# A change to a kernel

A Trainium2 kernel in raw Bass. Each change is traced through the code before it is run; then its result is given, and at the end why.

## The inputs

From the reference program:

~~~python
kernel_name = 'mk_adj_preln_d4_adj_r2_3e9f16'
~~~

The reference program's inputs, by name, type and shape:

~~~text
x: float32 [128, 128, 256]
adj: int32 [128, 128]
L0_gnn_W_heads: float32 [4, 256, 256]
L0_gnn_a_heads: float32 [4, 512]
L0_gnn_W_out: float32 [1024, 256]
L0_gnn_a_out: float32 [512]
L0_gnn_w1: float32 [256, 256]
L0_gnn_b1: float32 [256]
L0_gnn_w2: float32 [256, 256]
L0_gnn_b2: float32 [256]
L0_gnn_ln_gamma: float32 [256]
L0_gnn_ln_beta: float32 [256]
L1_gnn_Wq: float32 [256, 256]
L1_gnn_bq: float32 [256]
L1_gnn_Wk: float32 [256, 256]
L1_gnn_bk: float32 [256]
L1_gnn_Wv: float32 [256, 256]
L1_gnn_bv: float32 [256]
L1_gnn_Wo: float32 [256, 256]
L1_gnn_bo: float32 [256]
L2_gnn_W: float32 [256, 512]
L2_gnn_b: float32 [256]
L3_gnn_W: float32 [256, 128]
L3_gnn_a: float32 [2, 128, 1]
~~~

## The kernel

This version passes the check below. Parts that the changes do not touch are left out, as marked.

~~~python
import concourse.bass as bass
from concourse import mybir
from contextlib import ExitStack
ALU = mybir.AluOpType
ACT = mybir.ActivationFunctionType
AX = mybir.AxisListType
F32 = mybir.dt.float32
BF16 = mybir.dt.bfloat16
F32R = mybir.dt.float32r
I32 = mybir.dt.int32
EPS = 1e-5
MASKED = -1e11
SLOPE_L0 = 0.01
SLOPE_L3 = 0.2
HEADS_L1 = 8
# ... lines 16 to 35 stand in the diff
A_max A_exp A_recip A_norm A_pT A_attn
# ... lines 37 to 43 stand in the diff
E_stats3 E_moments3 E_var3 E_rstd3 E_z3 E_zT3 E_hT3 E_h E_hc E_fhi E_frest E_fmid E_fcopy E_fT E_fTc E_s E_slope E_leaky E_max E_exp E_recip E_pT E_attn
E_o E_left E_right
""".split()
def gnn_stack(nc, x, adj, w_heads, a_heads, w_out, a_out, w1, b1, w2, b2, gamma, beta,
              wqT, bq, wkT, bk, wvT, bv, woT, bo, wijT, b_l2, w_l3, a_l3, out):
    GRAPHS, N, D = x.shape
    P = 128
    assert N == P and D == 2 * P
    K = D // P
    H0 = w_heads.shape[0]
    HD = H0 * D
    KH = HD // P
    DH = D // HEADS_L1
    HPC = P // DH
    F3 = w_l3.shape[1]
    SCALE = float(DH) ** -0.5
    with ExitStack() as ctx:
        def sb(name, shape, dt=F32):
            return ctx.enter_context(nc.sbuf_tensor(name, shape, dt))
        def ps(name, shape):
            return ctx.enter_context(nc.psum_tensor(name, shape, F32))
        def sem(name):
            return ctx.enter_context(nc.semaphore(name))
        ident = sb("ident", [P, P])
# ... lines 68 to 74 stand in the diff
        mask = sb("mask", [P, P], BF16)
        deg = sb("deg", [P, 1])
        minus_half = sb("minus_half", [P, 1])
        eps = sb("eps", [P, 1])
        zeros = sb("zeros", [P, 2 * H0])
        wh_w = sb("wh_w", [P, K, H0, D])
        wa_w = sb("wa_w", [P, K, P])
        a0_b = sb("a0_b", [P, H0, 2 * D])
        wout_w = sb("wout_w", [P, KH, D + 2])
        aout_b = sb("aout_b", [P, 2 * D])
        w1_w = sb("w1_w", [P, K, D])
        w2_w = sb("w2_w", [P, K, D])
# ... lines 87 to 92 left out
        wv_w = sb("wv_w", [P, K, D])
        wo_w = sb("wo_w", [P, K, D])
        bq_c = sb("bq_c", [P, K])
        bk_c = sb("bk_c", [P, K])
        bv_b = sb("bv_b", [P, D])
        bo_b = sb("bo_b", [P, D])
        wij_w = sb("wij_w", [P, K, 2 * D])
        bl2_b = sb("bl2_b", [P, D])
        w3_w = sb("w3_w", [P, K, F3 + 2])
        a3_b = sb("a3_b", [P, 2 * F3])
        deg_bl2 = sb("deg_bl2", [P, D])
        products = sb("products", [P, D])
        def high_low(name, shape):
            return sb(name + "_high", shape, F32R), sb(name + "_low", shape, F32R)
# ... lines 107 to 112 stand in the diff
        A_st, A_mv, A_ve, A_rs = sb("A_st", [P, 6]), sb("A_mv", [P, 2]), sb("A_ve", [P, 1]), sb("A_rs", [P, 1])
        A_z, A_hT = sb("A_z_t", [P, D]), sb("A_hT_t", [P, D])
        A_hl = high_low("A_hT", [P, D])
        A_f = sb("A_f_t", [P, 2 * H0])
        A_f3, A_frest = sb("A_f3", [P, 3 * 2 * H0], BF16), sb("A_frest_t", [P, 2 * H0])
        A_fT = sb("A_fT_t", [P, P], BF16)
        A_l = sb("A_l", [P, H0, P])
        A_m, A_sum, A_rec = sb("A_m", [P, H0]), sb("A_sum_t", [P, H0]), sb("A_rec", [P, H0])
        whs = sb("whs", [P, H0, D])
        attnT = sb("attnT", [P, H0, P])
        B_e = sb("B_e", [P, HD])
        B_hl = high_low("B_h", [P, HD])
        wh2 = sb("wh2", [P, D + 2])
        C_f3, C_frest, C_fT = sb("C_f3", [P, 3 * 2], BF16), sb("C_frest_t", [P, 2]), sb("C_fT_t", [P, P], BF16)
        C_l, C_aT = sb("C_l", [P, P]), sb("C_aT", [P, P])
        C_m, C_sum, C_rec = sb("C_m", [P, 1]), sb("C_sum", [P, 1]), sb("C_rec", [P, 1])
        C_e, C_h, C_hb, C_hT, C_hid = (sb(n, [P, D]) for n in ("C_e", "C_h_t", "C_hb_t", "C_hT_t", "C_hid_t"))
        C_hl = high_low("C_hid", [P, D])
        C_y, C_g = sb("C_y_t", [P, D]), sb("C_g_t", [P, D])
# ... lines 132 to 139 stand in the diff
        F_m, F_rec = sb("F_m", [P, HEADS_L1]), sb("F_rec", [P, HEADS_L1])
        F_o = sb("F_o_t", [P, D])
        F_hl = high_low("F_oT", [P, D])
        E_st, E_mv, E_ve, E_rs = sb("E_st", [P, 6]), sb("E_mv", [P, 2]), sb("E_ve", [P, 1]), sb("E_rs", [P, 1])
        E_z, E_hT = sb("E_z_t", [P, D]), sb("E_hT_t", [P, D])
        E_hl = high_low("E_h", [P, D])
        E_ahl = high_low("E_ah", [P, 2 * D])
        E_h = sb("E_h_t", [P, F3 + 2])
        E_f3, E_frest, E_fT = sb("E_f3", [P, 3 * 2], BF16), sb("E_frest_t", [P, 2]), sb("E_fT_t", [P, P], BF16)
        E_l, E_aT = sb("E_l", [P, P]), sb("E_aT", [P, P])
        E_m, E_sum, E_rec = sb("E_m_t", [P, 1]), sb("E_sum", [P, 1]), sb("E_rec", [P, 1])
        pA = ps("pA", [P, 2, 512])
        pB = ps("pB", [P, 2, 512])
        pC = ps("pC", [P, 512])
        pF = ps("pF", [P, 2, 512])
        pE = ps("pE", [P, 512])
        S = {name: sem(name) for name in STEP_SEMAPHORES}
        weights_loaded = sem("weights_loaded")
        zeroed = sem("zeroed")
        consts_built = sem("consts_built")
# ... lines 160 to 168 left out
        def done(eng, name, g):
            eng.wait_ge(S[name], g + 1)
        def done_apart(eng, name, g):
            eng.wait_ge(consts_built, BUILT)
            done(eng, name, g)
        def done_before(eng, name, g):
            if not (isinstance(g, int) and g == 0):
                eng.wait_ge(S[name], g)
# ... lines 177 to 192 left out
        small_loads = [
            (b1_c[:, :], b1),
            (bq_c[:, :], bq),
            (bk_c[:, :], bk),
# ... lines 197 to 202 left out
            (aout_b[:, :], a_out.partition_broadcast(P)),
            (a3_b[:, :], a_l3.rearrange("t f one -> (t f one)").partition_broadcast(P)),
            (a0_b[:, :, :].rearrange("p h d -> p (h d)"), a_heads.rearrange("h d -> (h d)").partition_broadcast(P)),
        ]
        loads = [(adj_i[:, :], adj)]
        loads += [(wh_w[:, c, :, :], w_heads[:, c * P:(c + 1) * P, :].rearrange("h p d -> p h d")) for c in range(K)]
        loads += [(wout_w[:, :, 0:D], w_out.rearrange("(k p) d -> p k d", p=P)),
# ... lines 210 to 217 stand in the diff
        def _(sp):
            for dst, src in loads:
                sp.dma_start(dst, src).then_inc(weights_loaded, 16)
            def load(g, freed):
                if freed:
                    sp.wait_ge(stored, 16 * (g - SLOTS + 1))
                if not (isinstance(g, int) and g == 0):
                    sp.wait_ge(x_loaded, 16 * g)
                sp.dma_start(slot(g), x[g]).then_inc(x_loaded, 16)
            def store(g):
                done(sp, "E_left", g)
                done(sp, "E_right", g)
# ... lines 230 to 234 left out
                load(g + SLOTS, freed=True)
            for g in range(GRAPHS - SLOTS, GRAPHS):
                sp.wait_ge(stored, 16 * g)
                store(g)
            sp.wait_ge(stored, 16 * GRAPHS)
        @block.gpsimd
        def _(pool):
# ... lines 242 to 248 stand in the diff
            for t in (A_fT, C_fT, E_fT):
                pool.memset(t[:, :], 0.0).then_inc(zeroed, 1)
            pool.memset(wa_w[:, :, :], 0.0).then_inc(zeroed, 1)
            pool.memset(D_v[:, :, :], 1.0).then_inc(zeroed, 1)
# ... lines 253 to 264 stand in the diff
                                       base=-part * logits, pattern=[[-1, logits], [0, P]], channel_multiplier=1)\
                        .then_inc(consts_built, 1)
                    built += 1
                    pool.wait_ge(consts_built, built)
            assert built == BUILT
            pool.wait_ge(weights_loaded, LOADED)
            def rstd(chain, suffix, mv, ve, rs):
                def step(g):
                    done(pool, chain + "_moments" + suffix, g)
                    pool.tensor_tensor(ve[:, :], mv[:, 1:2], eps[:, :], ALU.add).then_inc(S[chain + "_var" + suffix], 1)
# ... lines 275 to 278 left out
            def split_in_three(chain, after, f, f3, rest):
# ... lines 280 to 282 left out
                def step(g):
                    done(pool, after, g)
                    pool.tensor_tensor(f3[:, 0:n], f, zero, ALU.add).then_inc(signal("_fhi"), 1)
                    done(pool, chain + "_fhi", g)
                    pool.tensor_tensor(rest[:, :], f, f3[:, 0:n], ALU.subtract).then_inc(signal("_frest"), 1)
                    done(pool, chain + "_frest", g)
                    pool.tensor_tensor(f3[:, n:2 * n], rest[:, :], zero, ALU.add).then_inc(signal("_fmid"), 1)
# ... lines 290 to 293 left out
            def low_part(after, signal, hl, x, cols):
                def step(g):
                    done(pool, after, g)
                    pool.tensor_tensor(hl[1][:, cols], x[:, cols], hl[0][:, cols].bitcast(F32), ALU.subtract)\
                        .then_inc(S[signal], 1)
                return step
            def C_xb(g):
                done(pool, "A_z", g)
                pool.tensor_tensor(slot(g), slot(g), beta_b[:, :], ALU.add).then_inc(S["C_xb"], 1)
            def C_hb_step(g):
                done(pool, "C_h", g)
                pool.tensor_tensor(C_hb[:, :], C_h[:, :], b2_b[:, :], ALU.add).then_inc(S["C_hb"], 1)
            def D_xb(g):
                done(pool, "D_z", g)
                pool.tensor_tensor(slot(g), slot(g), bo_b[:, :], ALU.add).then_inc(S["D_xb"], 1)
            def E_xb(g):
                done(pool, "E_z", g)
                pool.tensor_tensor(slot(g), slot(g), deg_bl2[:, :], ALU.add).then_inc(S["E_xb"], 1)
            def E_right(g):
                done(pool, "E_hc", g)
                done(pool, "E_z3", g)
                right = xs[:, g % SLOTS, F3:D]
                pool.tensor_tensor(right, right, E_h[:, 0:F3], ALU.add).then_inc(S["E_right"], 1)
            rounds(pool, POOL_ORDER, {
                "A_rstd": rstd("A", "", A_mv, A_ve, A_rs), "C_rstd": rstd("C", "", C_mv, C_ve, C_rs),
                "D_rstd": rstd("D", "", D_mv, D_ve, D_rs), "E_rstd": rstd("E", "", E_mv, E_ve, E_rs),
                "E_rstd3": rstd("E", "3", E_mv, E_ve, E_rs),
                "A_fcopy": split_in_three("A", "A_fc", A_f[:, :], A_f3, A_frest),
                "C_fcopy": split_in_three("C", "B_whc", wh2[:, D:D + 2], C_f3, C_frest),
                "E_fcopy": split_in_three("E", "E_hc", E_h[:, F3:F3 + 2], E_f3, E_frest),
# ... lines 324 to 329 stand in the diff
        def _(act):
            for dst, src in small_loads:
                act.dma_start(dst, src).then_inc(weights_loaded, 16)
            act.wait_ge(weights_loaded, LOADED)
            act.wait_ge(bq_scaled, 1)
            def relu_copy(after, signal, dst, src):
                def step(g):
                    done(act, after, g)
                    act.activation(dst, src, ACT.Relu).then_inc(S[signal], 1)
                return step
            def copy(after, signal, dst, src):
                def step(g):
                    done(act, after, g)
                    act.activation(dst, src, ACT.Copy).then_inc(S[signal], 1)
                return step
            def A_whc_hi(g):
                done(act, "A_wh_hi", g)
                done_before(act, "B_o", g)
                act.activation(whs[:, 2:4, :].rearrange("p h d -> p (h d)"), pA[:, 1, :], ACT.Copy).then_inc(S["A_whc_hi"], 1)
            def A_whc_lo(g):
                done(act, "A_wh_lo", g)
                act.activation(whs[:, 0:2, :].rearrange("p h d -> p (h d)"), pA[:, 0, :], ACT.Copy).then_inc(S["A_whc_lo"], 1)
            def A_slope(g):
                done(act, "A_s", g)
                act.activation(A_l[:, :, :].rearrange("p h m -> p (h m)"), pA[:, 0, :], ACT.Copy, scale=SLOPE_L0)\
                   .then_inc(S["A_slope"], 1)
            def A_exp(g):
                done(act, "A_max", g)
                for h in range(H0):
                    last = act.activation(A_l[:, h, :], A_l[:, h, :], ACT.Exp, bias=A_m[:, h:h + 1],
                                          accum_out=A_sum[:, h:h + 1])
                last.then_inc(S["A_exp"], 1)
            def A_attn(g):
                done(act, "A_pT", g)
                done_before(act, "B_o", g)
                act.activation(attnT[:, :, :].rearrange("p h m -> p (h m)"), pA[:, 1, :], ACT.Copy).then_inc(S["A_attn"], 1)
            def B_exp(g):
# ... lines 367 to 370 left out
                act.activation(B_e[:, :], B_e[:, :], ACT.Exp, scale=-1.0).then_inc(S["B_exp"], 1)
            def B_whc(g):
                done(act, "B_wh", g)
                done_before(act, "C_o", g)
                act.activation(wh2[:, :], pB[:, 0, 0:D + 2], ACT.Copy).then_inc(S["B_whc"], 1)
            def slope(chain, dst, src, alpha):
                def step(g):
                    done(act, chain + "_s", g)
                    act.activation(dst, src, ACT.Copy, scale=alpha).then_inc(S[chain + "_slope"], 1)
                return step
            def exp_and_sum(chain, t, minus_max, total):
                def step(g):
                    done(act, chain + "_max", g)
                    act.activation(t[:, :], t[:, :], ACT.Exp, bias=minus_max[:, :], accum_out=total[:, :])\
                       .then_inc(S[chain + "_exp"], 1)
                return step
            def C_oexp(g):
                done(act, "C_o", g)
                done(act, "C_recip", g)
                act.activation(C_e[:, :], pC[:, 0:D], ACT.Exp, scale=C_rec[:, :]).then_inc(S["C_oexp"], 1)
            def C_hidc(g):
# ... lines 392 to 404 stand in the diff
                    last = act.activation(F_s[:, h, :], pF[:, h // HPC, (h % HPC) * P:(h % HPC + 1) * P], ACT.Exp,
                                          bias=F_m[:, h:h + 1])
                last.then_inc(S["F_exp"], 1)
            def E_hc(g):
                done(act, "E_h", g)
                done_before(act, "E_right", g)
                act.activation(E_h[:, :], pE[:, 0:F3 + 2], ACT.Copy).then_inc(S["E_hc"], 1)
            rounds(act, ACT_ORDER, {
                "A_hT": relu_copy("A_zT", "A_hT", A_hT[:, :], pA[:, 0, 0:D]),
                "A_whc_hi": A_whc_hi, "A_whc_lo": A_whc_lo, "A_slope": A_slope, "A_exp": A_exp, "A_attn": A_attn,
                "A_fc": copy("A_f", "A_fc", A_f[:, :], pA[:, 0, 0:2 * H0]),
                "A_high": copy("A_hT", "A_high", A_hl[0][:, :], A_hT[:, :]),
                "B_exp": B_exp, "B_high": copy("B_h", "B_high", B_hl[0][:, :], B_e[:, :]), "B_whc": B_whc,
                "C_slope": slope("C", C_l[:, :], pC[:, 0:P], SLOPE_L0),
                "C_exp": exp_and_sum("C", C_l, C_m, C_sum),
                "C_attn": copy("C_pT", "C_attn", C_aT[:, :], pC[:, P:2 * P]),
                "C_oexp": C_oexp,
# ... lines 422 to 428 stand in the diff
                "E_high": relu_copy("E_z", "E_high", E_hl[0][:, :], E_z[:, :]),
                "E_ahhigh": copy("E_ah", "E_ahhigh", E_ahl[0][:, :], pE[:, :]),
                "E_hT3": relu_copy("E_zT3", "E_hT3", E_hT[:, :], pE[:, D:2 * D]),
                "E_hc": E_hc,
                "E_slope": slope("E", E_l[:, :], pE[:, 384:512], SLOPE_L3),
                "E_exp": exp_and_sum("E", E_l, E_m, E_sum),
                "E_attn": copy("E_pT", "E_attn", E_aT[:, :], pE[:, 256:384]),
            })
        @block.vector
        def _(dve):
            dve.wait_ge(weights_loaded, LOADED)
            dve.wait_ge(consts_built, BUILT)
            dve.tensor_copy(adj_f[:, :], adj_i[:, :]).then_inc(adj_ready, 1)
            dve.wait_ge(adj_ready, 1)
            dve.tensor_reduce(deg[:, :], adj_f[:, :], AX.X, ALU.add).then_inc(dve_setup, 1)
            dve.tensor_scalar(products[:, 0:P], adj_f[:, :], 0.0, -1.0, ALU.is_gt, ALU.add).then_inc(deg_ready, 1)
            dve.wait_ge(deg_ready, 1)
            dve.tensor_scalar(mask[:, :], products[:, 0:P], -MASKED, None, ALU.mult).then_inc(dve_setup, 1)
            dve.tensor_copy(ident_bf[:, :], ident[:, :]).then_inc(dve_setup, 1)
            dve.tensor_scalar(bq_c[:, :], bq_c[:, :], SCALE, None, ALU.mult).then_inc(bq_scaled, 1)
            dve.wait_ge(dve_setup, 3)
            dve.tensor_scalar(deg_bl2[:, :], bl2_b[:, :], deg[:, 0:1], None, ALU.mult).then_inc(dve_setup, 1)
            dve.tensor_scalar(adj_deg[:, P:2 * P], ident[:, :], deg[:, 0:1], None, ALU.mult).then_inc(dve_setup, 1)
            count = 5
            dots = [(wh_w[:, c, h, :], a0_b[:, h, t * D:(t + 1) * D], wa_w[:, c, t * H0 + h:t * H0 + h + 1])
                    for c in range(K) for h in range(H0) for t in range(2)]
            dots += [(wout_w[:, c, 0:D], aout_b[:, t * D:(t + 1) * D], wout_w[:, c, D + t:D + t + 1])
                     for c in range(KH) for t in range(2)]
            dots += [(w3_w[:, c, 0:F3], a3_b[:, t * F3:(t + 1) * F3], w3_w[:, c, F3 + t:F3 + t + 1])
                     for c in range(K) for t in range(2)]
            for w, a, dot in dots:
                dve.tensor_tensor_reduce(products[:, 0:a.shape[1]], w, a, 1.0, 0.0, ALU.mult, ALU.add, dot)\
                   .then_inc(dve_setup, 1)
                count += 1
                dve.wait_ge(dve_setup, count)
# ... lines 464 to 470 stand in the diff
                dve.tensor_copy(flat(high), flat(w)).then_inc(dve_setup, 1)
                count += 1
            dve.wait_ge(dve_setup, count)
            for w, (high, low) in splits:
                dve.tensor_tensor(flat(low), flat(w), flat(high).bitcast(F32), ALU.subtract).then_inc(dve_setup, 1)
                count += 1
            assert count == DVE_SETUP
            def stats(chain, suffix, x, st, after):
                def step(g):
                    dve.wait_ge(consts_built, BUILT)
# ... lines 481 to 488 left out
            def normalise(chain, suffix, z, mv, rs):
                def step(g):
                    done(dve, chain + "_rstd" + suffix, g)
                    dve.tensor_scalar(z[:, :], slot(g), mv[:, 0:1], rs[:, 0:1], ALU.subtract, ALU.mult)\
                       .then_inc(S[chain + "_z" + suffix], 1)
                return step
            def copy(after, signal, dst, src):
                def step(g):
                    done(dve, after, g)
                    dve.tensor_copy(dst, src).then_inc(S[signal], 1)
                return step
            def low_part(after, signal, hl, x, cols):
                def step(g):
                    done(dve, after, g)
                    dve.tensor_tensor(hl[1][:, cols], x[:, cols], hl[0][:, cols].bitcast(F32), ALU.subtract)\
                       .then_inc(S[signal], 1)
                return step
            def A_leaky(g):
                done(dve, "A_slope", g)
                flat = A_l[:, :, :].rearrange("p h m -> p (h m)")
                dve.tensor_tensor(flat, pA[:, 0, :], flat, ALU.max).then_inc(S["A_leaky"], 1)
            def A_max(g):
                done(dve, "A_leaky", g)
                dve.tensor_reduce(A_m[:, :], A_l[:, :, :], AX.X, ALU.max, negate=True).then_inc(S["A_max"], 1)
            def A_norm(g):
                done(dve, "A_recip", g)
                dve.tensor_tensor(A_l[:, :, :], A_l[:, :, :], A_rec[:, :].unsqueeze(2).to_broadcast([P, H0, P]), ALU.mult)\
                   .then_inc(S["A_norm"], 1)
            def B_h(g):
                done(dve, "B_exp", g)
                dve.scalar_tensor_tensor(out=B_e[:, :], in0=B_e[:, :], scalar=-1.0,
                                         in1=pB[:, :, :].rearrange("p b n -> p (b n)"),
                                         op0=ALU.add, op1=ALU.max).then_inc(S["B_h"], 1)
# ... lines 522 to 536 left out
            def C_min(g):
                done(dve, "C_oexp", g)
                dve.tensor_scalar(C_e[:, :], C_e[:, :], 1.0, -1.0, ALU.min, ALU.add).then_inc(S["C_min"], 1)
            def C_h_step(g):
                done(dve, "C_min", g)
                done_before(dve, "C_hb", g)
                dve.scalar_tensor_tensor(out=C_h[:, :], in0=pC[:, 0:D], scalar=C_rec[:, :], in1=C_e[:, :],
                                         op0=ALU.mult, op1=ALU.max).then_inc(S["C_h"], 1)
            def C_y_step(g):
                done(dve, "C_ffn", g)
                done(dve, "C_hb", g)
                dve.tensor_tensor(C_y[:, :], pC[:, D:2 * D], C_hb[:, :], ALU.add).then_inc(S["C_y"], 1)
            def C_g_step(g):
                done(dve, "C_moments", g)
                dve.scalar_tensor_tensor(out=C_g[:, :], in0=C_y[:, :], scalar=C_mv[:, 0:1], in1=gamma_b[:, :],
                                         op0=ALU.subtract, op1=ALU.mult).then_inc(S["C_g"], 1)
            def C_x1(g):
                done(dve, "C_g", g)
                done(dve, "C_rstd", g)
# ... lines 556 to 572 stand in the diff
                   .then_inc(S["D_vc"], 1)
            def F_max(g):
                done(dve, "F_s", g)
                s = pF[:, :, :].rearrange("p b (h n) -> p (b h) n", n=P)
                dve.tensor_reduce(F_m[:, :], s, AX.X, ALU.max, negate=True).then_inc(S["F_max"], 1)
            def F_recip(g):
                done(dve, "F_o", g)
                o = pF[:, :, :].rearrange("p b (h d) -> p (b h) d", d=P)
                dve.reciprocal(F_rec[:, :].unsqueeze(2), o[:, :, DH:DH + 1]).then_inc(S["F_recip"], 1)
            def F_on(g):
                done(dve, "F_recip", g)
                o = pF[:, :, :].rearrange("p b (h d) -> p (b h) d", d=P)
                dve.tensor_tensor(F_o[:, :].rearrange("p (h d) -> p h d", h=HEADS_L1), o[:, :, 0:DH],
                                  F_rec[:, :].unsqueeze(2).to_broadcast([P, HEADS_L1, DH]), ALU.mult)\
                   .then_inc(S["F_on"], 1)
            def F_x2(g):
                done(dve, "F_out", g)
                done(dve, "D_xb", g)
                dve.tensor_tensor(slot(g), pF[:, 1, D:2 * D], slot(g), ALU.add).then_inc(S["F_x2"], 1)
            def E_low_step(g):
                done(dve, "E_high", g)
                dve.scalar_tensor_tensor(out=E_hl[1][:, :], in0=E_z[:, :], scalar=0.0, in1=E_hl[0][:, :].bitcast(F32),
                                         op0=ALU.max, op1=ALU.subtract).then_inc(S["E_low"], 1)
            def E_x3(g):
                done(dve, "E_m", g)
                done(dve, "E_xb", g)
                dve.tensor_tensor(slot(g), pE[:, 0:D], slot(g), ALU.add).then_inc(S["E_x3"], 1)
            def E_left(g):
                done(dve, "E_o", g)
                done(dve, "E_recip", g)
                left = xs[:, g % SLOTS, 0:F3]
                dve.scalar_tensor_tensor(out=left, in0=pE[:, 384:512], scalar=E_rec[:, :], in1=left,
                                         op0=ALU.mult, op1=ALU.add).then_inc(S["E_left"], 1)
            rounds(dve, DVE_ORDER, {
                "A_stats": stats("A", "", slot, A_st, lambda g: dve.wait_ge(x_loaded, 16 * (g + 1))),
                "A_moments": moments("A", "", A_st, A_mv), "A_z": normalise("A", "", A_z, A_mv, A_rs),
                "A_fTc": copy("A_fT", "A_fTc", A_fT[0:3 * 2 * H0, :], pA[0:3 * 2 * H0, 1, 0:P // 2].bitcast(BF16)),
                "A_leaky": A_leaky, "A_max": A_max, "A_recip": recip("A", A_rec, A_sum), "A_norm": A_norm,
                "B_h": B_h, "B_low": low_part("B_high", "B_low", B_hl, B_e, slice(0, HD // 2)),
                "C_fTc": copy("C_fT", "C_fTc", C_fT[0:6, :], pC[0:6, D:D + P // 2].bitcast(BF16)),
                "C_leaky": leaky("C", C_l, pC[:, 0:P]), "C_max": minus_max("C", C_m, C_l),
                "C_recip": recip("C", C_rec, C_sum), "C_min": C_min, "C_h": C_h_step, "C_y": C_y_step,
                "C_stats": stats("C", "", lambda g: C_y[:, :], C_st, lambda g: done(dve, "C_y", g)),
# ... lines 616 to 622 stand in the diff
                "E_low": E_low_step, "E_ahlow": low_part("E_ahhigh", "E_ahlow", E_ahl, pE, slice(0, 2 * D)),
                "E_x3": E_x3,
                "E_stats3": stats("E", "3", slot, E_st, lambda g: done(dve, "E_x3", g)),
                "E_moments3": moments("E", "3", E_st, E_mv), "E_z3": normalise("E", "3", E_z, E_mv, E_rs),
                "E_fTc": copy("E_fT", "E_fTc", E_fT[0:6, :], pE[0:6, 256:256 + P // 2].bitcast(BF16)),
                "E_leaky": leaky("E", E_l, pE[:, 384:512]), "E_max": minus_max("E", E_m, E_l),
                "E_recip": recip("E", E_rec, E_sum), "E_left": E_left,
            })
        @block.tensor
        def _(pe):
            pe.wait_ge(consts_built, BUILT)
# ... lines 634 to 636 left out
            pe.wait_ge(dve_setup, DVE_SETUP)
            def transposes(dst, src, n):
                for j in range(n):
                    last = pe.transpose(dst[:, j * P:(j + 1) * P], src[:, j * P:(j + 1) * P], ident[:, :])
                return last
            def add_mask(dst, heads):
                m = mask[:, :] if heads == 1 else mask[:, :].unsqueeze(1).to_broadcast([P, heads, P])
                pe.matmul(dst, ident_bf[:, :], m, start=True, stop=False)
            def project(dst, hT, w):
# ... lines 646 to 657 stand in the diff
                                            w_hl[0][:, k, :], w_hl[1][:, k, :]) for k in range(K)])
            def A_zT(g):
                done(pe, "A_z", g)
                done_before(pe, "A_attn", g)
                transposes(pA[:, 0, :], A_z, K).then_inc(S["A_zT"], 1)
            def A_f(g):
                done(pe, "A_hT", g)
                project(pA[:, 0, 0:P], A_hT, wa_w).then_inc(S["A_f"], 1)
            def A_wh_hi(g):
                done(pe, "A_low", g)
                wh = [w[:, :, 2:4, :].rearrange("p k h d -> p k (h d)") for w in wh_hl]
                split_project(pA[:, 1, :], A_hl, wh).then_inc(S["A_wh_hi"], 1)
            def A_wh_lo(g):
                done(pe, "A_fc", g)
                wh = [w[:, :, 0:2, :].rearrange("p k h d -> p k (h d)") for w in wh_hl]
                split_project(pA[:, 0, :], A_hl, wh).then_inc(S["A_wh_lo"], 1)
            def logits_transposed(dst, f3):
                n = f3.shape[1]
                return pe.transpose(dst[0:n, 0:P // 2].bitcast(BF16), f3[:, :], ident_bf[:, :])
            def A_fT_step(g):
                done(pe, "A_fcopy", g)
                done(pe, "A_whc_hi", g)
                logits_transposed(pA[:, 1, :], A_f3).then_inc(S["A_fT"], 1)
            def A_s(g):
# ... lines 682 to 685 left out
                for h in range(H0):
                    last = pe.matmul(pA[:, 0, h * P:(h + 1) * P], pick0[:, H0 + h, :], A_fT[:, :],
                                     start=False, stop=(h == H0 - 1))
                last.then_inc(S["A_s"], 1)
            def A_pT(g):
                done(pe, "A_norm", g)
                transposes(pA[:, 1, :], A_l[:, :, :].rearrange("p h m -> p (h m)"), H0).then_inc(S["A_pT"], 1)
            def B_o(g):
# ... lines 694 to 696 left out
                for k in range(KH):
                    h, c = k // K, k % K
                    last = pe.matmul(pB[:, k // 4, (k % 4) * P:(k % 4 + 1) * P], whs[:, h, c * P:(c + 1) * P],
                                     attnT[:, h, :], start=True, stop=True)
                last.then_inc(S["B_o"], 1)
            def B_wh(part):
                def step(g):
# ... lines 704 to 707 left out
                    for k in range(part * KH // 4, (part + 1) * KH // 4):
                        high, low = (t[:, k * P:(k + 1) * P] for t in B_hl)
                        for i, (a, w) in enumerate(((high, wout_hl[0]), (high, wout_hl[1]), (low, wout_hl[0]))):
                            last = pe.matmul(pB[:, 0, 0:D + 2], a, w[:, k, :],
                                             start=(k == 0 and i == 0), stop=(k == KH - 1 and i == 2))
                    if part == 3:
                        last.then_inc(S["B_wh"], 1)
                return step
            def C_fT_step(g):
                done(pe, "C_fcopy", g)
                done_before(pe, "C_y", g)
                logits_transposed(pC[:, D:2 * D], C_f3).then_inc(S["C_fT"], 1)
            def one_head(dst, fT, signal):
                add_mask(dst, 1)
                pe.matmul(dst, fT[:, :], pick[:, 0, :], start=False, stop=False)
                pe.matmul(dst, pick[:, 1, :], fT[:, :], start=False, stop=True).then_inc(S[signal], 1)
            def C_s(g):
                done(pe, "C_fTc", g)
                one_head(pC[:, 0:P], C_fT, "C_s")
            def C_pT(g):
                done(pe, "C_exp", g)
                pe.transpose(pC[:, P:2 * P], C_l[:, :], ident[:, :]).then_inc(S["C_pT"], 1)
            def C_o(g):
                done(pe, "C_attn", g)
                pe.matmul(pC[:, 0:D], C_aT[:, :], wh2[:, 0:D], start=True, stop=True).then_inc(S["C_o"], 1)
            def C_hT_step(g):
                done(pe, "C_h", g)
                transposes(pC[:, D:2 * D], C_h, K).then_inc(S["C_hT"], 1)
            def transposed_product(dst, w, hT):
                for c in range(K):
                    for k in range(K):
                        last = pe.matmul(dst[:, c * P:(c + 1) * P], w[:, k, c * P:(c + 1) * P], hT[:, k * P:(k + 1) * P],
                                         start=(k == 0), stop=(k == K - 1))
                return last
            def C_hid_step(g):
                done(pe, "C_hTc", g)
                transposed_product(pC[:, 0:D], w1_w, C_hT).then_inc(S["C_hid"], 1)
            def C_ffn(g):
                done(pe, "C_low", g)
                split_project(pC[:, D:2 * D], C_hl, w2_hl).then_inc(S["C_ffn"], 1)
            def D_zT(g):
                done(pe, "D_z", g)
# ... lines 750 to 772 stand in the diff
            def F_pT_step(g):
                done(pe, "F_exp", g)
                transposes(pF[:, :, :].rearrange("p b n -> p (b n)"), F_s[:, :, :].rearrange("p h m -> p (h m)"), HEADS_L1)\
                    .then_inc(S["F_pT"], 1)
            def F_o_step(c):
                def step(g):
                    if c == 0:
                        done(pe, "D_vc", g)
                        done(pe, "F_pTc", g)
                    v = D_v[:, :, :].rearrange("p h d -> p (h d)")
                    for h in range(c * HPC, (c + 1) * HPC):
                        last = pe.matmul(pF[:, c, (h % HPC) * P:(h % HPC + 1) * P], F_pT[:, h, :],
                                         v[:, h * (DH + 1):h * (DH + 1) + P], start=True, stop=True)
                    if c == K - 1:
                        last.then_inc(S["F_o"], 1)
                return step
            def F_oT_step(g):
                done(pe, "F_on", g)
                transposes(pF[:, 1, :], F_o, K).then_inc(S["F_oT"], 1)
            def F_out(g):
                done(pe, "F_low", g)
                split_project(pF[:, 1, D:2 * D], F_hl, wo_hl).then_inc(S["F_out"], 1)
            def E_ah(g):
                done(pe, "E_low", g)
                done_before(pe, "E_left", g)
                for c in range(K):
                    for i, h in enumerate(E_hl):
                        last = pe.matmul(pE[:, c * D:(c + 1) * D], h[:, c * P:(c + 1) * P], adj_deg[:, :],
                                         start=(i == 0), stop=(i == 1))
                last.then_inc(S["E_ah"], 1)
            def E_m(g):
                done(pe, "E_ahlow", g)
                split_product(pE[:, 0:D], [(*(t[:, c * D + side * P:c * D + (side + 1) * P] for t in E_ahl),
                                            *(w[:, c, (1 - side) * D:(2 - side) * D] for w in wij_hl))
                                           for c in range(K) for side in range(2)]).then_inc(S["E_m"], 1)
            def E_zT3(g):
                done(pe, "E_z3", g)
                transposes(pE[:, D:2 * D], E_z, K).then_inc(S["E_zT3"], 1)
            def E_h_step(g):
                done(pe, "E_hT3", g)
                project(pE[:, 0:F3 + 2], E_hT, w3_w).then_inc(S["E_h"], 1)
            def E_fT_step(g):
                done(pe, "E_fcopy", g)
                logits_transposed(pE[:, 256:384], E_f3).then_inc(S["E_fT"], 1)
            def E_s(g):
                done(pe, "E_fTc", g)
                one_head(pE[:, 384:512], E_fT, "E_s")
            def E_pT(g):
                done(pe, "E_exp", g)
                pe.transpose(pE[:, 256:384], E_l[:, :], ident[:, :]).then_inc(S["E_pT"], 1)
            def E_o(g):
                done(pe, "E_attn", g)
                pe.matmul(pE[:, 384:512], E_aT[:, :], E_h[:, 0:F3], start=True, stop=True).then_inc(S["E_o"], 1)
# ... lines 826 to 869 left out
~~~

## The check

Each version is built for the chip and then run in the instruction-level simulator with its race detector on. The run must end, and the outputs must be finite and agree with the reference within bounds. A version can fail by a data race, a semaphore race, a deadlock, NaN or inf, wrong values, a read of memory that it has not written, or a refusal by the build. The simulator fills memory that was never written with NaN and refuses most reads of bytes that still belong to an earlier tile. The race detector takes semaphore waits and drains, with what follows from them, as order. Queue order serves between TensorE's matmuls and transposes, except in the row-tile case below; on another engine it does not order a compute instruction's write after an earlier compute instruction's read, whatever the distance. It also counts as data races, when nothing orders them, two engines on one PSUM bank and 32-partition quadrant, reads included; two matmuls from different row tiles of one tiling mode into one bank and quadrant; and two Pool instructions in which different Q7 cores both read or both write the same 16 partitions, the cores being counted from each operand's start partition. A wait on an engine's compute instruction covers its earlier compute instructions. Most reads of SBUF or PSUM bytes last written under another tensor's name are refused, padding included.

## Change 1, to the kernel above

~~~diff
--- before.py
+++ after.py
@@ -16,20 +16,21 @@
 SLOTS = 8
 CHAINS = "ABCDFE"
 PE_ORDER = """
-F_s.0 C_fT F_s C_s A_zT B_o A_f E_ah A_wh_hi F_pT E_m C_pT A_wh_lo F_o.0 A_fT C_o D_zT A_s E_zT3 F_o E_h C_hT
-D_k.0 C_hid E_fT D_kv B_wh.0 F_oT E_s B_wh.1 A_pT C_ffn D_q B_wh.2 E_pT F_out B_wh E_o
+B_o F_s.0 A_zT C_fT F_s C_s A_f E_ah A_wh_hi A_wh_lo D_zT C_pT E_m C_o A_fT F_pT D_k.0 A_s F_o.0 E_zT3 C_hT
+D_kv E_h F_o B_wh.0 C_hid E_fT F_oT B_wh.1 E_s D_q B_wh.2 C_ffn A_pT E_pT B_wh F_out E_o
 """.split()
 ACT_ORDER = """
-E_high A_hT C_slope A_high F_exp E_ahhigh C_exp A_fc B_exp F_pTc C_attn A_whc_hi A_whc_lo B_high C_oexp
-A_slope E_hT3 D_hT E_hc C_hTc A_exp C_hidc C_high E_slope F_high E_exp D_qc A_attn E_attn B_whc
+B_exp A_hT E_high A_high C_slope A_fc E_ahhigh C_exp F_exp D_hT C_attn A_whc_hi A_whc_lo B_high C_oexp F_pTc
+D_high A_slope E_hT3 D_kc E_hc C_hTc A_exp C_hidc C_high E_slope F_high D_qc E_exp D_qhigh A_attn E_attn B_whc
 """.split()
 DVE_ORDER = """
-E_stats A_stats E_moments A_moments D_stats C_fTc A_z D_moments E_z F_max E_low C_leaky C_max D_z E_ahlow
-C_recip E_x3 E_stats3 B_h E_moments3 A_fTc E_z3 B_low C_min C_h A_leaky A_max F_recip F_on E_fTc A_recip
-A_norm D_kc E_leaky D_vc F_low E_max C_y C_stats C_moments C_g C_x1 F_x2 E_recip E_left
+A_stats A_moments D_stats E_stats D_moments A_z E_moments C_fTc E_z D_z E_low C_leaky C_max F_max B_h E_ahlow
+C_recip A_fTc E_x3 E_stats3 E_moments3 E_z3 C_min C_h A_leaky B_low A_max D_khigh F_recip F_on A_recip E_fTc
+D_vc A_norm E_leaky E_max F_low D_klow C_y C_stats C_moments C_g F_x2 E_recip C_x1 E_left
 """.split()
 POOL_ORDER = """
-C_fcopy A_rstd E_rstd A_low D_rstd E_xb A_fcopy E_rstd3 E_fcopy D_xb C_hb C_xb C_low B_low2 C_rstd E_right
+C_fcopy A_rstd C_xb E_rstd D_rstd E_xb A_low A_fcopy E_rstd3 D_low B_low2 C_hb E_fcopy C_low D_xb E_right
+D_qlow C_rstd
 """.split()
 STEP_SEMAPHORES = """
 A_stats A_moments A_var A_rstd A_z A_zT A_hT A_high A_low A_f A_fc A_fhi A_frest A_fmid A_fcopy A_wh_hi A_wh_lo A_whc_hi A_whc_lo A_fT A_fTc A_s A_slope A_leaky
@@ -37,7 +38,7 @@
 B_o B_neg B_exp B_h B_high B_low B_low2 B_wh B_whc
 C_fhi C_frest C_fmid C_fcopy C_fT C_fTc C_s C_slope C_leaky C_max C_exp C_recip C_pT C_attn C_o C_oexp C_min C_h C_hb C_hT C_hTc C_hid C_hidc C_high C_low C_ffn C_y
 C_stats C_moments C_var C_rstd C_xb C_g C_x1
-D_stats D_moments D_var D_rstd D_z D_xb D_zT D_hT D_q D_kv D_qc D_kc D_vc
+D_stats D_moments D_var D_rstd D_z D_xb D_zT D_hT D_high D_low D_kv D_kc D_khigh D_klow D_vc D_q D_qc D_qhigh D_qlow
 F_s F_max F_exp F_pT F_pTc
 F_o F_recip F_on F_oT F_high F_low F_out F_x2
 E_stats E_moments E_var E_rstd E_z E_high E_low E_xb E_ah E_ahhigh E_ahlow E_m E_x3
@@ -68,7 +69,6 @@
         ident_bf = sb("ident_bf", [P, P], BF16)
         pick0 = sb("pick0", [P, 2 * H0, P], BF16)
         pick = sb("pick", [P, 2, P], BF16)
-        head_of = sb("head_of", [P, HPC])
         adj_i = sb("adj_i", [P, P], I32)
         adj_f = sb("adj_f", [P, P])
         adj_deg = sb("adj_deg", [P, 2 * P], F32R)
@@ -107,6 +107,7 @@
         wh_hl = high_low("wh", [P, K, H0, D])
         wout_hl = high_low("wout", [P, KH, D + 2])
         w2_hl = high_low("w2", [P, K, D])
+        wv_hl = high_low("wv", [P, K, D])
         wo_hl = high_low("wo", [P, K, D])
         wij_hl = high_low("wij", [P, K, 2 * D])
         xs = sb("xs", [P, SLOTS, D])
@@ -132,8 +133,10 @@
         C_st, C_mv, C_ve, C_rs = sb("C_st", [P, 6]), sb("C_mv", [P, 2]), sb("C_ve", [P, 1]), sb("C_rs", [P, 1])
         D_st, D_mv, D_ve, D_rs = sb("D_st", [P, 6]), sb("D_mv", [P, 2]), sb("D_ve", [P, 1]), sb("D_rs", [P, 1])
         D_z, D_hT = sb("D_z_t", [P, D]), sb("D_hT_t", [P, D])
-        D_q = sb("D_q_t", [P, K, P])
-        D_k = sb("D_k_t", [P, K, HPC, P])
+        D_hl = high_low("D_hT", [P, D])
+        D_q, D_k = sb("D_q_t", [P, D]), sb("D_k_t", [P, K, P])
+        D_qhl = high_low("D_q", [P, D])
+        D_khl = high_low("D_k", [P, K, HPC, P])
         D_v = sb("D_v_t", [P, HEADS_L1 + P // (DH + 1), DH + 1])
         F_s = sb("F_s_t", [P, HEADS_L1, P])
         F_pT = sb("F_pT_t", [P, HEADS_L1, P])
@@ -210,8 +213,8 @@
                   (w3_w[:, :, 0:F3], w_l3.rearrange("(k p) d -> p k d", p=P))]
         loads += [(t[:, :, :], w.rearrange("(k p) d -> p k d", p=P))
                   for t, w in ((w1_w, w1), (w2_w, w2), (wq_w, wqT), (wk_w, wkT), (wv_w, wvT), (wo_w, woT), (wij_w, wijT))]
-        ZEROED, BUILT = 12, 9
-        DVE_SETUP = 6 + 2 * (K * H0 + KH + K) + 2 * 5
+        ZEROED, BUILT = 13, 7
+        DVE_SETUP = 6 + 2 * (K * H0 + KH + K) + 2 * 6
         LOADED = 16 * (len(loads) + len(small_loads))
         block = ctx.enter_context(nc.Block())
         @block.sync
@@ -242,7 +245,8 @@
             pool.memset(ident[:, :], 0.0).then_inc(zeroed, 1)
             pool.memset(pick0[:, :, :], 0.0).then_inc(zeroed, 1)
             pool.memset(pick[:, :, :], 0.0).then_inc(zeroed, 1)
-            pool.memset(head_of[:, :], 1.0).then_inc(zeroed, 1)
+            for t in D_khl:
+                pool.memset(t[:, :, :, :].bitcast(F32), 0.0).then_inc(zeroed, 1)
             pool.memset(minus_half[:, :], -0.5).then_inc(zeroed, 1)
             pool.memset(eps[:, :], EPS).then_inc(zeroed, 1)
             pool.memset(zeros[:, :], 0.0).then_inc(zeroed, 1)
@@ -253,12 +257,7 @@
             pool.wait_ge(zeroed, ZEROED)
             pool.affine_select(out=ident[:, :], in_=ident[:, :], compare_op=ALU.not_equal, fill=1.0, base=0,
                                pattern=[[-1, P]], channel_multiplier=1).then_inc(consts_built, 1)
-            pool.affine_select(out=head_of[:, :], in_=head_of[:, :], compare_op=ALU.is_ge, fill=0.0, base=0,
-                               pattern=[[-DH, HPC]], channel_multiplier=1).then_inc(consts_built, 1)
-            pool.wait_ge(consts_built, 2)
-            pool.affine_select(out=head_of[:, :], in_=head_of[:, :], compare_op=ALU.is_ge, fill=0.0, base=DH - 1,
-                               pattern=[[DH, HPC]], channel_multiplier=-1).then_inc(consts_built, 1)
-            built = 3
+            built = 1
             for t, logits in ((pick0, 2 * H0), (pick, 2)):
                 for part in range(3):
                     pool.affine_select(out=t[:, :, :], in_=t[:, :, :], compare_op=ALU.not_equal, fill=1.0,
@@ -324,6 +323,8 @@
                 "A_low": low_part("A_high", "A_low", A_hl, A_hT, slice(0, D)),
                 "B_low2": low_part("B_high", "B_low2", B_hl, B_e, slice(HD // 2, HD)),
                 "C_low": low_part("C_high", "C_low", C_hl, C_hid, slice(0, D)),
+                "D_low": low_part("D_high", "D_low", D_hl, D_hT, slice(0, D)),
+                "D_qlow": low_part("D_qhigh", "D_qlow", D_qhl, D_q, slice(0, D)),
                 "C_xb": C_xb, "C_hb": C_hb_step, "D_xb": D_xb, "E_xb": E_xb, "E_right": E_right,
             })
         @block.scalar
@@ -392,13 +393,23 @@
                 done(act, "C_hid", g)
                 act.activation(C_hid[:, 0:P], pC[:, 0:P], ACT.Relu, bias=b1_c[:, 0:1])
                 act.activation(C_hid[:, P:D], pC[:, P:D], ACT.Relu, bias=b1_c[:, 1:2]).then_inc(S["C_hidc"], 1)
+            def D_kc(g):
+                done(act, "D_kv", g)
+                done_before(act, "D_klow", g)
+                for c in range(K):
+                    last = act.activation(D_k[:, c, :], pB[:, 1, c * P:(c + 1) * P], ACT.Identity, bias=bk_c[:, c:c + 1])
+                last.then_inc(S["D_kc"], 1)
             def D_qc(g):
                 done(act, "D_q", g)
-                done_before(act, "F_s", g)
+                done_before(act, "D_qlow", g)
                 for c in range(K):
-                    last = act.activation(D_q[:, c, :], pB[:, 1, c * P:(c + 1) * P], ACT.Identity,
+                    last = act.activation(D_q[:, c * P:(c + 1) * P], pB[:, 1, c * P:(c + 1) * P], ACT.Identity,
                                           bias=bq_c[:, c:c + 1], scale=SCALE)
                 last.then_inc(S["D_qc"], 1)
+            def D_qhigh(g):
+                done(act, "D_qc", g)
+                done_before(act, "F_s", g)
+                act.activation(D_qhl[0][:, :], D_q[:, :], ACT.Copy).then_inc(S["D_qhigh"], 1)
             def F_exp(g):
                 done(act, "F_max", g)
                 for h in range(HEADS_L1):
@@ -422,7 +433,8 @@
                 "C_hTc": copy("C_hT", "C_hTc", C_hT[:, :], pC[:, D:2 * D]),
                 "C_hidc": C_hidc, "C_high": copy("C_hidc", "C_high", C_hl[0][:, :], C_hid[:, :]),
                 "D_hT": relu_copy("D_zT", "D_hT", D_hT[:, :], pB[:, 1, 0:D]),
-                "D_qc": D_qc, "F_exp": F_exp,
+                "D_high": copy("D_hT", "D_high", D_hl[0][:, :], D_hT[:, :]),
+                "D_kc": D_kc, "D_qc": D_qc, "D_qhigh": D_qhigh, "F_exp": F_exp,
                 "F_pTc": copy("F_pT", "F_pTc", F_pT[:, :, :].rearrange("p h n -> p (h n)"),
                               pF[:, :, :].rearrange("p b n -> p (b n)")),
                 "F_high": copy("F_oT", "F_high", F_hl[0][:, :], pF[:, 1, 0:D]),
@@ -464,7 +476,7 @@
             dve.wait_ge(adjT_done, 1)
             dve.tensor_copy(adj_deg[:, 0:P], pA[:, 0, 0:P]).then_inc(dve_setup, 1)
             count += 1
-            splits = [(wh_w, wh_hl), (wout_w, wout_hl), (w2_w, w2_hl), (wo_w, wo_hl), (wij_w, wij_hl)]
+            splits = [(wh_w, wh_hl), (wout_w, wout_hl), (w2_w, w2_hl), (wv_w, wv_hl), (wo_w, wo_hl), (wij_w, wij_hl)]
             flat = lambda t: t[:, :, :, :].rearrange("p k h d -> p (k h d)") if len(t.shape) == 4 \
                 else t[:, :, :].rearrange("p k d -> p (k d)")
             for w, (high, low) in splits:
@@ -556,17 +568,22 @@
                 done(dve, "C_xb", g)
                 dve.scalar_tensor_tensor(out=slot(g), in0=C_g[:, :], scalar=C_rs[:, 0:1], in1=slot(g),
                                          op0=ALU.mult, op1=ALU.add).then_inc(S["C_x1"], 1)
-            def D_kc(g):
-                done(dve, "D_kv", g)
+            def own_block(t, h):
+                return t[h * DH:(h + 1) * DH, :, h, :]
+            def D_khigh(g):
+                done(dve, "D_kc", g)
                 done_before(dve, "F_s", g)
-                for c in range(K):
-                    src = pB[:, 1, c * P:(c + 1) * P].unsqueeze(1).to_broadcast([P, HPC, P])
-                    own = head_of[:, :].unsqueeze(2).to_broadcast([P, HPC, P])
-                    last = dve.scalar_tensor_tensor(out=D_k[:, c, :, :], in0=src, scalar=bk_c[:, c:c + 1], in1=own,
-                                                    op0=ALU.add, op1=ALU.mult)
-                last.then_inc(S["D_kc"], 1)
+                for h in range(HPC):
+                    last = dve.tensor_copy(own_block(D_khl[0], h), D_k[h * DH:(h + 1) * DH, :, :])
+                last.then_inc(S["D_khigh"], 1)
+            def D_klow(g):
+                done(dve, "D_khigh", g)
+                for h in range(HPC):
+                    last = dve.tensor_tensor(own_block(D_khl[1], h), D_k[h * DH:(h + 1) * DH, :, :],
+                                             own_block(D_khl[0], h).bitcast(F32), ALU.subtract)
+                last.then_inc(S["D_klow"], 1)
             def D_vc(g):
-                done(dve, "D_kv", g)
+                done(dve, "D_kc", g)
                 done_before(dve, "F_o", g)
                 heads = lambda t: t.rearrange("p (h d) -> p h d", h=HEADS_L1)
                 dve.tensor_tensor(D_v[:, 0:HEADS_L1, 0:DH], heads(pB[:, 1, D:2 * D]), heads(bv_b[:, :]), ALU.add)\
@@ -616,7 +633,7 @@
                 "C_moments": moments("C", "", C_st, C_mv), "C_g": C_g_step, "C_x1": C_x1,
                 "D_stats": stats("D", "", slot, D_st, lambda g: done(dve, "C_x1", g)),
                 "D_moments": moments("D", "", D_st, D_mv), "D_z": normalise("D", "", D_z, D_mv, D_rs),
-                "D_kc": D_kc, "D_vc": D_vc, "F_max": F_max, "F_recip": F_recip, "F_on": F_on,
+                "D_khigh": D_khigh, "D_klow": D_klow, "D_vc": D_vc, "F_max": F_max, "F_recip": F_recip, "F_on": F_on,
                 "F_low": low_part("F_high", "F_low", F_hl, pF[:, 1, :], slice(0, D)), "F_x2": F_x2,
                 "E_stats": stats("E", "", slot, E_st, lambda g: done(dve, "F_x2", g)),
                 "E_moments": moments("E", "", E_st, E_mv), "E_z": normalise("E", "", E_z, E_mv, E_rs),
@@ -646,12 +663,12 @@
                 for k in range(K):
                     last = pe.matmul(dst, hT[:, k * P:(k + 1) * P], w[:, k, :], start=(k == 0), stop=(k == K - 1))
                 return last
-            def split_product(dst, parts):
+            def split_product(dst, parts, opens=True):
                 terms = []
                 for a_high, a_low, b_high, b_low in parts:
                     terms += [(a_high, b_high), (a_high, b_low), (a_low, b_high)]
                 for i, (a, b) in enumerate(terms):
-                    last = pe.matmul(dst, a, b, start=(i == 0), stop=(i == len(terms) - 1))
+                    last = pe.matmul(dst, a, b, start=(opens and i == 0), stop=(i == len(terms) - 1))
                 return last
             def split_project(dst, hl, w_hl):
                 return split_product(dst, [(hl[0][:, k * P:(k + 1) * P], hl[1][:, k * P:(k + 1) * P],
@@ -750,23 +767,24 @@
                 done_in_round(pe, "B_h", "D", g)
                 transposes(pB[:, 1, :], D_z, K).then_inc(S["D_zT"], 1)
             def D_q_step(g):
-                done(pe, "D_kc", g)
                 done(pe, "D_vc", g)
                 transposed_product(pB[:, 1, 0:D], wq_w, D_hT).then_inc(S["D_q"], 1)
             def D_k_step(g):
                 done(pe, "D_hT", g)
                 transposed_product(pB[:, 1, 0:D], wk_w, D_hT)
             def D_v_step(g):
-                project(pB[:, 1, D:2 * D], D_hT, wv_w).then_inc(S["D_kv"], 1)
+                done(pe, "D_low", g)
+                split_project(pB[:, 1, D:2 * D], D_hl, wv_hl).then_inc(S["D_kv"], 1)
             def F_s_step(c):
                 def step(g):
                     if c == 0:
-                        done(pe, "D_qc", g)
-                        done(pe, "D_kc", g)
+                        done(pe, "D_klow", g)
+                        done(pe, "D_qlow", g)
                         done_before(pe, "F_x2", g)
                     add_mask(pF[:, c, :].rearrange("p (h m) -> p h m", h=HPC), HPC)
-                    last = pe.matmul(pF[:, c, :], D_q[:, c, :], D_k[:, c, :, :].rearrange("p h m -> p (h m)"),
-                                     start=False, stop=True)
+                    q_high, q_low = (t[:, c * P:(c + 1) * P] for t in D_qhl)
+                    k_high, k_low = (t[:, c, :, :].rearrange("p h m -> p (h m)") for t in D_khl)
+                    last = split_product(pF[:, c, :], [(q_high, q_low, k_high, k_low)], opens=False)
                     if c == K - 1:
                         last.then_inc(S["F_s"], 1)
                 return step
~~~

### Trace

1. The diff, hunk by hunk.
 - The four engine orders are rewritten. `B_o` moves to the head of PE and `B_exp` to the head of ACT; D_high, D_low, D_khigh, D_klow, D_qhigh and D_qlow are new, and D_kc moves from DVE to ACT.
 - Step semaphores gain those names.
 - `head_of` is dropped; `wv_hl`, `D_hl`, `D_qhl` and `D_khl` are added, with plain `D_q` and a smaller `D_k`.
 - The constants become ZEROED 13, BUILT 7 and DVE_SETUP with 2*6.
 - Pool gets two memsets of `D_khl`, loses the `head_of` selects and gains two low parts.
 - ACT gets D_kc, D_high and D_qhigh.
 - DVE gets D_khigh and D_klow, and D_vc now waits on D_kc.
 - PE: `split_product` gets `opens`, V and the scores use split products, and D_q loses its D_kc wait.

2. Counts. Memsets are ident, pick0, pick, two D_khl, minus_half, eps, zeros, three fT, wa_w and D_v, which makes 13. Selects are 1 + 2*3 = 7. DVE setup reaches 5, then the dots, the transposes' copy (6), then 6 highs and 6 lows. If the formula's first factor 2 is the two dots per chunk, K*H0+KH+K matches the `dots` lists. All three constants agree.

3. Space. H0 = 4, KH = 8, DH = 32, HPC = 4. Additions per partition: D_khl 8192, wv_hl 4096, D_hl 2048, D_qhl 2048, D_k 1024; removed: the old D_k at 4096. Net is about 13 KiB. The visible tensors, plus wq, wk and four bias or scale tensors at their evident sizes, come to about 197,200 bytes, or near 199 KB with rounding of small ones. The Trainium skill's SBUF page gives about 208 KiB (212,992 bytes) usable, so over 13 KB remains.

4. Are the new operands legal? `own_block(t, h)` is `t[h*32:(h+1)*32, :, h, :]`, shape [32, 2, 128], as is `D_k[h*32:..., :, :]`. Starts are 0, 32, 64, 96. Both inputs of the D_klow subtraction start in the same quadrant, so the VectorE two-input hang clause is not met. Matmul operands in F_s are both F32R, with 128 stationary columns and 512 moving, one bank. The zeroing goes through `.bitcast(F32)`; zero has no low bits to round. Whether the builder insists on an F32R writer there is not visible, and no fault is claimed.

5. Zeros in D_khl: does anything read or write them before Pool is done? Pool waits `zeroed` 13 before any select; DVE and PE both open with `wait_ge(consts_built, BUILT)`. Off-block parts stay zero, since D_khigh and D_klow write only own blocks. The head mask is thus equivalent to the old `own` product.

6. Values. D_kc gives k + bk; D_qc gives SCALE*q + bq_c, which was prescaled. F_s adds high*high, high*low and low*high. `add_mask` opens with start=True over the whole bank, and `opens=False` keeps all three accumulating. V has its first matmul start=True at columns D:2D; K's finished columns 0:D keep their data, since `first_mm` clears bits only.

7. Bank pB 1. D_zT is followed by D_hT on ACT; D_k waits D_hT; D_v waits D_low and raises D_kv; D_kc on ACT waits D_kv; D_vc on DVE waits D_kc, so ACT and DVE reads do not overlap. D_q waits D_vc, and that implies D_kc. The removed wait is covered.

8. Buffer reuse, graph g then g+1.
 - D_k: D_kc has `done_before(act, "D_klow", g)`, covering D_khigh as well.
 - D_khl: D_khigh waits F_s of the previous graph, and D_klow waits D_khigh.
 - D_q: D_qc waits D_qlow, which followed D_qhigh.
 - D_qhl: D_qhigh waits F_s; the Pool write of the low half follows D_qhigh.
 - D_hl: D_high follows D_hT, which follows D_zT, issued on PE after the previous D_v; a wait on PE covers its earlier instructions.
 - D_hT is read by Pool D_low, which precedes D_kv and therefore the next D_zT.

9. `B_o` now precedes `F_s.0`, which formerly waited D_qc before B_o wrote pB bank 1. Can B_o meet the D_qc read? B_o consumes attnT, written by A_attn; ACT_ORDER puts D_qc before A_attn in the round before. The explicit waits of B_o, three lines, are left out. The same goes for B_whc reading pB bank 0: formerly C_s ahead of B_o implied C_fcopy and so B_whc, now only a hidden wait could. This stays open; nothing printed shows it missing.

10. B_exp first on ACT overwrites B_e. Its reader B_low2 precedes the previous B_wh through waits in left-out lines; B_wh multiplies those low halves, and B_o follows B_wh on PE. If B_exp waits B_o, as its pB read needs, the reuse is ordered.

11. Deadlock, taking one graph lag per letter of CHAINS. PE B_o and F_s.0 need only last-round signals. DVE reaches A_z after Pool A_rstd; A_zT, C_fT, C_fTc, F_s and C_s follow. E_z and D_z come after their rstds, then E_low frees E_ah. Pool A_low frees A_wh_hi, and A_fc frees A_wh_lo. D_zT needs B_h: DVE C_leaky, C_max, F_max, B_h all have their inputs.
 C_pT, E_m and C_o come next; C_attn sits behind F_exp and D_hT, both ready. F_pTc then D_high, Pool D_low after E_rstd3, PE D_kv: E_rstd3 needs E_m, which is earlier on PE.

12. The round's second half. D_kc follows E_hT3, whose E_zT3 is ahead of D_kv. D_khigh needs D_kc; F_recip needs F_o, which waits no later DVE step. D_vc waits the F_o of the previous graph in this round, already ahead of D_q on PE. E_fTc needs E_fT, from Pool E_fcopy after C_hb. D_q, then D_qc; E_exp needs E_max; D_qhigh; A_attn needs A_pT. F_out needs F_low; C_y needs C_ffn, issued earlier. Pool D_qlow precedes C_rstd, and DVE C_x1 comes after. E_left needs E_o, from E_attn. No cycle appears.

13. Other moved steps. C_xb early waits A_z and C_x1 waits C_xb. C_x1 at the end is met by next round's `D_stats`, which waits it. C_rs is rewritten only after C_moments of the next graph, later on DVE than C_x1. D_xb waits D_z and F_x2 waits D_xb.

14. Weighing. No certain fault was found. The riskiest new access is B_o's early write of pB; its bank 1 part is closed by `A_attn` standing after `D_qc` on ACT, provided B_o waits A_attn, and its bank 0 part rests on unseen waits, which would give a data race if absent. Second is the F32 zeroing of F32R tiles at the build. The forecast is a pass.

Verdict before the run: it passes the check (chance of passing: 77 in 100).

### Result

The version passed the check.

## Why change 1 passed

A near version failed with a data race:

~~~text
PsumBankConflict: PSUM bank conflict (core 0): DVE READ(pB) and the earlier Activation READ(pB) both use PSUM bank 3, partitions 0-31, and nothing orders them: the earlier instruction is Activation instruction #83 and engine DVE is only synchronized with Activation instructions through #80.
Prior Instruction I-856 : ACT Activation out=[dt.float32@D_k_t_set+128:[[256, 128], [1, 128]]] in=[dt.float32@pB_set+640:[[1024, 128], [1, 128]], dt.float32@bk_c_set+1:[[2, 128], [1, 1]], 1, 0] func=ActivationFunctionType.Identity  update:S[D_kc]++1
[cut]
~~~

From that version to this one:

~~~diff
--- before.py
+++ after.py
@@ -17,18 +17,18 @@
 CHAINS = "ABCDFE"
 PE_ORDER = """
-F_s.0 B_o F_s E_ah C_fT A_zT C_s A_f D_zT A_wh_hi A_wh_lo C_pT E_m A_fT F_pT A_s C_o F_o.0 E_zT3 D_k.0 E_h
-C_hT F_o D_kv C_hid E_fT A_pT D_q F_oT E_s B_wh.0 C_ffn B_wh.1 F_out E_pT B_wh.2 E_o B_wh
+B_o F_s.0 A_zT C_fT F_s C_s A_f E_ah A_wh_hi A_wh_lo D_zT C_pT E_m C_o A_fT F_pT D_k.0 A_s F_o.0 E_zT3 C_hT
+D_kv E_h F_o B_wh.0 C_hid E_fT F_oT B_wh.1 E_s D_q B_wh.2 C_ffn A_pT E_pT B_wh F_out E_o
 """.split()
 ACT_ORDER = """
-E_high B_exp A_hT A_high E_ahhigh C_slope A_fc B_high C_exp F_exp C_attn A_whc_hi A_whc_lo D_hT F_pTc A_slope
-C_oexp E_hT3 D_high A_exp E_hc C_hTc D_kc C_hidc C_high E_slope F_high A_attn D_qc E_exp D_qhigh E_attn B_whc
+B_exp A_hT E_high A_high C_slope A_fc E_ahhigh C_exp F_exp D_hT C_attn A_whc_hi A_whc_lo B_high C_oexp F_pTc
+D_high A_slope E_hT3 D_kc E_hc C_hTc A_exp C_hidc C_high E_slope F_high D_qc E_exp D_qhigh A_attn E_attn B_whc
 """.split()
 DVE_ORDER = """
-E_stats D_stats A_stats D_moments E_moments A_moments E_z D_z E_low A_z F_max C_fTc B_h C_leaky C_max C_recip
-E_ahlow A_fTc E_x3 E_stats3 E_moments3 E_z3 A_leaky C_min A_max C_h B_low A_recip F_recip A_norm F_on D_vc
-E_fTc D_khigh D_klow E_leaky F_low E_max C_y C_stats C_moments F_x2 E_recip C_g E_left C_x1
+A_stats A_moments D_stats E_stats D_moments A_z E_moments C_fTc E_z D_z E_low C_leaky C_max F_max B_h E_ahlow
+C_recip A_fTc E_x3 E_stats3 E_moments3 E_z3 C_min C_h A_leaky B_low A_max D_khigh F_recip F_on A_recip E_fTc
+D_vc A_norm E_leaky E_max F_low D_klow C_y C_stats C_moments C_g F_x2 E_recip C_x1 E_left
 """.split()
 POOL_ORDER = """
-E_rstd D_rstd A_rstd C_fcopy A_low E_xb A_fcopy E_rstd3 C_xb D_xb D_low E_fcopy C_hb C_low B_low2 E_right
+C_fcopy A_rstd C_xb E_rstd D_rstd E_xb A_low A_fcopy E_rstd3 D_low B_low2 C_hb E_fcopy C_low D_xb E_right
 D_qlow C_rstd
 """.split()
@@ -584,5 +584,5 @@
                 last.then_inc(S["D_klow"], 1)
             def D_vc(g):
-                done(dve, "D_kv", g)
+                done(dve, "D_kc", g)
                 done_before(dve, "F_o", g)
                 heads = lambda t: t.rearrange("p (h d) -> p h d", h=HEADS_L1)
@@ -768,5 +768,4 @@
                 transposes(pB[:, 1, :], D_z, K).then_inc(S["D_zT"], 1)
             def D_q_step(g):
-                done(pe, "D_kc", g)
                 done(pe, "D_vc", g)
                 transposed_product(pB[:, 1, 0:D], wq_w, D_hT).then_inc(S["D_q"], 1)
~~~

`D_kc` on ACT and `D_vc` on DVE both read `pB[:, 1, ...]`, at columns 0:D and D:2D of one PSUM bank. `D_kc` waits for `D_kv`. If `D_vc` waited only for `D_kv` too and stood ahead of `D_khigh` and of every other DVE step whose waits cover `D_kc`, nothing would order the two reads.

The near version had exactly that. Its message pairs a DVE read of `pB` with `D_kc`'s second activation (`pB_set+640`, which is 512 + 128) in bank 3. DVE was synchronized with ACT only through #80, and the activation is #83. The DVE reader is not named, but it can only be `D_vc`: the other DVE step that reads that bank is `B_h`, and it waits for `B_exp`, which follows the previous round's `D_kc` on ACT.

Here `D_vc` has `done(dve, "D_kc", g)`, and `D_kc` is incremented by the last activation, so both ACT reads are over. The new order also puts `D_khigh`, which waits for `D_kc`, ahead of `D_vc` in the DVE order; in the near version `D_vc` stood first. `D_q_step` may drop its `D_kc` wait because `D_vc` implies it.

The rule is in the check: two engines on one bank and quadrant count as a race, reads included. The Trainium skill's PSUM page reports such colliding reads on trn2 as `PSUM_COLLISION` with wrong data. This kernel on a chip: not run.

The trace in hindsight. The forecast was right. Step 7 decided it, since it found the two reads of `pB` bank 1 separated by the `D_kc` wait and the dropped `D_q` wait covered. Step 14 ranked `B_o`'s early write as riskier; the near version broke at step 7's place.

Recounted: 13 memsets, 7 selects, net growth 13,312 bytes less 16 for `head_of`; the SBUF total, with H0 = 4 and F3 = 128, comes to about 197,520 bytes, so the margin stands.

Steps 9 and 10 rested on left-out waits of `B_o` and `B_exp`. The pass settles for the checker those doubts and step 4's question about F32 zeroing of F32R tiles.

To carry over. When a PSUM evacuation moves to another engine, list every other reader of the same bank and quadrant and check that one waits for the other's completion; a shared wait for the producing matmul does not order two readers.
